# A change to a kernel

A Trainium2 kernel in raw Bass. Each change is traced through the code before it is run; then its result is given, and at the end why.

## The inputs

From the reference program:

~~~python
kernel_name = 'mk_adj_preln_d4_adj_r2_7baa1c'
~~~

The reference program's inputs, by name, type and shape:

~~~text
x: float32 [128, 64, 384]
adj: float32 [128, 64, 64]
L0_gnn_W_left: float32 [2, 384, 384]
L0_gnn_W_right: float32 [2, 384, 384]
L0_gnn_W_lin: float32 [2, 384, 384]
L0_gnn_b_lin: float32 [2, 384]
L0_gnn_ln_a: float32 [2, 384]
L0_gnn_ln_b: float32 [2, 384]
L1_gnn_Wq: float32 [384, 384]
L1_gnn_bq: float32 [384]
L1_gnn_Wk: float32 [384, 384]
L1_gnn_bk: float32 [384]
L1_gnn_Wv: float32 [384, 384]
L1_gnn_bv: float32 [384]
L1_gnn_beta: float32 []
L2_gnn_Wl: float32 [2, 384, 384]
L2_gnn_bl: float32 [2, 384]
L2_gnn_Ws: float32 [2, 384, 384]
L2_gnn_bs: float32 [2, 384]
L2_gnn_Wr: float32 [2, 384, 384]
L2_gnn_br: float32 [2, 384]
L2_gnn_ln_w: float32 [2, 384]
L2_gnn_ln_b: float32 [2, 384]
L3_gnn_Wq: float32 [384, 384]
L3_gnn_Wk: float32 [384, 384]
L3_gnn_Wv: float32 [384, 384]
L3_gnn_bv: float32 [384]
L3_gnn_Wo: float32 [384, 384]
L3_gnn_bo: float32 [384]
~~~

## The kernel

This version passes the check below. Parts that the changes do not touch are left out, as marked.

~~~python
from contextlib import ExitStack
import numpy as np
import concourse.bass as bass
from concourse import mybir
F32 = mybir.dt.float32
F32R = mybir.dt.float32r
ALU = mybir.AluOpType
ACT = mybir.ActivationFunctionType
AX = mybir.AxisListType
P = 128
S = 64
H = 384
C = H // P
B = 128
T = 4
GT = T * P
# ... lines 17 to 22 left out
TEMPER = float(np.sqrt(H))
# ... lines 24 to 27 left out
LN_EPS = 1e-5
OFF_BLOCK = -1e30
(V_L0B0, V_L0B1, V_L0A0, V_L0A1, V_L0N0, V_L0N1, V_BQ, V_BK, V_BV, V_BL0, V_BL1, V_BS0, V_BS1, V_BR0, V_BR1,
 V_G0, V_G1, V_N0, V_N1, V_BV3, V_BO3) = range(21)
K_ID, K_UP, K_LOW, K_SUP, K_OFF = range(5)
PHASES = [
# ... lines 34 to 46 stand in the diff
class Group:
    def __init__(self, turn, p):
        self.turn, self.p = turn, p
    def __add__(self, d):
        return Group(self.turn, self.p + d)
    @property
    def par(self):
        return self.p % 2
    @property
    def index(self):
        return self.turn * 2 + self.p
    @property
    def slot(self):
        return ((self.turn + self.p // 2) % 2) * 2 + self.p % 2
class Steps:
    def __init__(self, sem):
        self.sem, self.per, self.base = sem, 4, LEAD
    def at(self, g, k):
        return g.turn * (2 * self.per) + (g.p * self.per + k + 1 + self.base)
    def next_phase(self):
        self.base += NG * self.per
class Loads:
    def __init__(self, sems):
        self.sems, self.base, self.used = sems, 1, True
    def sem(self, g):
        return self.sems[g.par]
    def at(self, g):
        return g.turn * 16 + 16 * (g.p // 2 + 1 + self.base)
    def next_phase(self):
        self.base += NG // 2 if self.used else 0
def graph_layers(nc, x_in, adj, w_all, v_all, v_cols, beta, masks, x_mid, z_mid, out):
    x_view = [t.rearrange("(g t p) f -> g p t f", p=P, t=T) for t in (x_in, x_mid, z_mid, out)]
# ... lines 79 to 81 left out
    with ExitStack() as ctx:
        def sb(name, shape, dt=F32):
            return ctx.enter_context(nc.sbuf_tensor(name, shape, dt))
        def sem(name):
            return ctx.enter_context(nc.semaphore(name))
# ... lines 87 to 90 left out
        rows = sb("rows", [P, 5, H])
# ... lines 92 to 94 left out
        x_ring = sb("x_ring", [P, 4, T, H])
# ... lines 96 to 109 left out
        psum = ctx.enter_context(nc.psum_tensor("psum", [P, 8, 512], F32))
        pp = [psum[:, b, :] for b in (0, 1)]
# ... lines 112 to 116 left out
        at = [0]
        def take(*shape):
# ... lines 119 to 125 left out
            return view.rearrange(f"p ({' '.join(names)}) -> p {' '.join(names)}",
                                  **dict(zip(names, shape)))
        q_T = take(2, C, GT)
# ... lines 129 to 141 left out
        at[0] = 0
# ... lines 143 to 145 left out
        at[0] = 2 * C * GT
# ... lines 147 to 152 left out
        d_sb = take(2, P)
        d_T = take(2, 2, P)
        junk = take(P)
        c_sb = take(2, H)
        y_sb = take(2, H)
        bstats = take(2, 6)
# ... lines 159 to 165 stand in the diff
        boot, mask_in, par_in = sem("boot"), sem("mask_in"), sem("par_in")
        col_in, w_in, w_split, room_clear = sem("col_in"), sem("w_in"), sem("w_split"), sem("room_clear")
        init_done = sem("init_done")
        A = {n: s.at for n, s in st.items()}
        def done(ins, name):
            return ins.then_inc(st[name].sem, 1)
        def after(eng, name, g, k):
            eng.wait_ge(st[name].sem, A[name](g, k))
        def settle(eng):
            eng.sem_inc(settled, 1)
# ... lines 176 to 179 left out
        def n_parts(ph):
            return ph["wT"] * C + ph["wN"] * T
        def set_per(ph):
            kind = ph["kind"]
            used = "relu hi lo pp evac_n s ex tp " + {
                "gnn": "evac_t aup alt t1 t2 t3 dd dT cx bs ba rp sq dn rc nbb z1 ",
                "gcn": "um nm dd dg dT dT2 cx cc bs ba rp rr vv sq nbb z1 ",
                "att1": "evac_t kxd kxa stt mxr sub sm ri n0 n1 pt av o y xr bm bm2 ",
# ... lines 188 to 194 stand in the diff
                    1 if name in ("ve", "rstd", "nb", "bm", "bm2") else T
            ld["z_in"].used = bool(ph["norm"])
            ld["adj_in2"].used = not kind.startswith("att")
            st["pp"].per = C + n_parts(ph)
            st["evac_n"].per = ph["wN"] * T
            if kind == "gnn":
                st["evac_t"].per = ph["wT"] * C
            if kind.startswith("att"):
                st["evac_t"].per = C
                st["kxd"].per, st["kxa"].per = C - 1, 1
                st["tp"].per = st["pt"].per = C * T
        def end_phase():
            for s in (*st.values(), *ld.values()):
                s.next_phase()
        def reset():
            for s in st.values():
                s.base = LEAD
            for s in ld.values():
# ... lines 213 to 219 left out
        def enter(eng, n):
            if n:
                for par in (0, 1):
                    eng.wait_ge(ld["stored"].sems[par], 16 * ld["stored"].base)
        def sweep(eng, body):
            with eng.Fori(0, LOOP) as turn:
                for p in (0, 1):
                    body(Group(turn, p), True, True)
            body(Group(LOOP, 0), True, False)
            body(Group(LOOP, 1), False, False)
        def evac_of_part(eng, ph, g, j):
            kind = ph["kind"]
# ... lines 232 to 241 stand in the diff
            return 16 * sum(len(p["rows"]) for p in PHASES[:n + 1])
        def w_total(n):
            return sum(len(p["mats"]) for p in PHASES[:n + 1])
        block = ctx.enter_context(nc.Block())
# ... lines 246 to 251 stand in the diff
                sp.dma_start(cols_all[:, i], v_cols[r]).then_inc(col_in, 16)
            for n, ph in phases():
                xs, zs = x_view[0 if n < 2 else 1], x_view[2]
                xd = x_view[3] if n == len(PHASES) - 1 else x_view[1]
                from_z = ph["norm"] is not None
                enter(sp, n)
                def load_x(src, g, index):
                    sp.wait_ge(ld["stored"].sem(g), ld["stored"].at(g + -4))
                    sp.dma_start(x_ring[:, bass.ds(g.slot, 1)].rearrange("p a t f -> p (a t) f"),
                                 src[bass.ds(index, 1)].rearrange("a p t f -> p (a t) f")).then_inc(
                                     ld["x_in"].sem(g), 16)
                def load_z(g, index):
                    after(sp, "pp", g + -1, C - 1)
                    sp.dma_start(z_sb[:], zs[bass.ds(index, 1)].rearrange("a p t f -> p (a t) f")).then_inc(
                        ld["z_in"].sem(g), 16)
                def load_adj(ph, g, index):
                    if ph["kind"].startswith("att"):
                        sp.dma_start(adjc[:, g.par], adjc_view[bass.ds(index, 1)].rearrange(
                            "a p t k -> p (a t) k")).then_inc(ld["adj_in"].sem(g), 16)
                    else:
                        for a in (0, 1):
                            sp.dma_start(adjx[a * S:(a + 1) * S, g.par, :, a * S:(a + 1) * S],
                                         adj_view[bass.ds(index, 1), a].rearrange("z q t k -> q (z t) k")).then_inc(
                                             (ld["adj_in"] if a == 0 else ld["adj_in2"]).sem(g), 16)
                def load_w(n, m):
                    first = w_total(n - 1) + m
                    if first:
                        sp.wait_ge(w_split, 2 * first)
# ... lines 280 to 287 stand in the diff
                for i, r in enumerate(ph["rows"]):
                    sp.dma_start(rows[:, i], v_all[r:r + 1, :].to_broadcast([P, H])).then_inc(par_in, 16)
# ... lines 290 to 301 stand in the diff
                    after(sp, "z1" if ph["first"] else "xb" if ph["kind"] == "att3" else "xr", g, T - 1)
                    dst = zs if ph["first"] else xd
                    sp.dma_start(dst[bass.ds(g.index, 1)].rearrange("a p t f -> p (a t) f"),
                                 x_ring[:, bass.ds(g.slot, 1)].rearrange("p a t f -> p (a t) f")).then_inc(
                                     ld["stored"].sem(g), 16)
                    if two:
                        load_adj(ph, g + 2, (g + 2).index)
                with sp.Fori(0, LOOP - 1) as turn:
                    for p in (0, 1):
                        g = Group(turn, p)
                        body(g, True, True)
                        load_x(xs, g + 4, (g + 4).index)
                nxt = PHASES[n + 1] if n + 1 < len(PHASES) else None
                for k in range(4):
                    g = Group(LOOP - 1 + k // 2, k % 2)
                    if nxt and k == 2:
                        load_w(n + 1, 0)
                        if nxt["norm"]:
                            load_z(g + 2, 0)
                    if nxt and k == 3:
                        for m in range(1, len(nxt["mats"])):
# ... lines 323 to 329 stand in the diff
                sp.wait_ge(ld["stored"].sems[par], 16 * ld["stored"].base)
        @block.gpsimd
        def _(pool):
            for s in st.values():
                pool.sem_inc(s.sem, LEAD)
            for s in ld.values():
# ... lines 336 to 342 left out
            for n, ph in phases():
# ... lines 344 to 350 left out
                if kind.startswith("att"):
                    nc.gpsimd.memset(k_x[:, 1], 0.0).then_inc(room_clear, 1)
                    def shift(g, t):
                        b = t % 2
                        after(pool, "mxr", g, t)
                        if kind == "att3":
# ... lines 357 to 372 left out
                    def body(g, one, two):
                        for t in range(T):
# ... lines 375 to 378 left out
                            if t == 0 and two:
# ... lines 380 to 384 left out
                else:
                    if kind == "gnn":
                        def upper(g, t):
                            if t == 0:
                                pool.wait_ge(ld["adj_in"].sem(g), ld["adj_in"].at(g))
                                pool.wait_ge(ld["adj_in2"].sem(g), ld["adj_in2"].at(g))
                            after(pool, "t1", g, t - 2)
                            done(nc.gpsimd.tensor_tensor(up[:, t % 2], adjx[:, g.par, t], mask[:, K_UP], ALU.mult),
                                 "aup")
                    def root_of(g, t):
                        b = t % 2
                        after(pool, "ba" if kind == "gnn" else "vv", g, t)
                        after(pool, "dn" if kind == "gnn" else "z1", g, t - 2)
                        if kind == "gnn":
                            done(nc.gpsimd.tensor_tensor(root[:, b:b + 1], bmv[:, b, 1:2], halfs[:, 0, 0:1], ALU.pow),
                                 "sq")
                        else:
                            done(nc.gpsimd.tensor_tensor(scl[:, b:b + 1], rden2[:, b:b + 1], halfs[:, 1, 0:1],
                                                         ALU.pow), "sq")
                    def affine(g, t):
                        b = t % 2
                        if ph["second"]:
                            after(pool, "z1", g, t)
                            done(nc.gpsimd.tensor_tensor(y_sb[:, b], y_sb[:, b], rows[:, ph["wN"]], ALU.mult), "m1")
# ... lines 409 to 414 stand in the diff
                        norm_root(Group(0, 1))
                    def body(g, one, two):
                        for t in range(T):
                            if kind == "gnn":
                                for v in tile_at(g, t + 2, one):
                                    upper(*v)
                            root_of(g, t)
                            affine(g, t)
                            if t == 0 and two and not ph["norm"]:
                                norm_root(g + 2)
                    if kind == "gnn":
# ... lines 426 to 429 left out
        def _(pe):
# ... lines 431 to 433 left out
            for n, ph in phases():
                kind = ph["kind"]
                nT, nP = ph["wT"] * C, n_parts(ph)
                enter(pe, n)
                def turn_h(g, first=False):
                    if ph["norm"]:
                        pe.wait_ge(ld["z_in"].sem(g), ld["z_in"].at(g))
                    else:
                        after(pe, "z", g, T - 1)
                    for c in range(C):
                        if c < 2 and not first:
                            evac_of_part(pe, ph, g + -1, nP - 2 + c)
                        elif c == 2:
                            after(pe, "relu", g, 0)
                        for t in range(T):
                            mm = nc.tensor.transpose(pp[bank(g, c)][:, t * P:(t + 1) * P],
                                                     z_sb[:, t, c * P:(c + 1) * P], ident)
                        done(mm, "pp")
                def bank(g, k):
                    return (g.p * st["pp"].per + k) % 2
                def project(g, j):
# ... lines 455 to 458 left out
                    else:
                        evac_of_part(pe, ph, g, j - 2)
                    dst = pp[bank(g, C + j)]
                    k = 0
                    for c in range(C):
                        for wpart, hpart in ((w_hi, h_hi), (w_hi, h_lo), (w_lo, h_hi)):
                            if j < nT:
                                m, oc = divmod(j, C)
                                mm = nc.tensor.matmul(dst, wpart[:, m, c, oc * P:(oc + 1) * P], hpart[:, c, :],
                                                      start=(k == 0), stop=(k == 3 * C - 1))
                            else:
                                m, t = divmod(j - nT, T)
                                mm = nc.tensor.matmul(dst[:, 0:H], hpart[:, c, t * P:(t + 1) * P],
                                                      wpart[:, ph["wT"] + m, c, :],
                                                      start=(k == 0), stop=(k == 3 * C - 1))
                            k += 1
                    done(mm, "pp")
# ... lines 476 to 483 stand in the diff
                            for a in (0, 1):
                                mm = nc.tensor.matmul(
                                    scores[a * S:(a + 1) * S, c * 256:(c + 1) * 256],
                                    q_T[:, g.par, c, t * P + a * S:t * P + (a + 1) * S],
                                    k_x[:, g.par, c, 2 * t + a].rearrange("p h k -> p (h k)"), start=True, stop=True)
                        done(mm, "s")
# ... lines 490 to 498 left out
                    def mix(g, t):
# ... lines 500 to 502 left out
                        after(pe, "olo" if kind == "att3" else "o", g, t - 1)
                        for c in range(C):
                            for j in range(HC):
                                h = c * HC + j
                                mm = nc.tensor.matmul(ob[j * HD:(j + 1) * HD, c * P:(c + 1) * P],
                                                      v_att[:, g.par, t, h * HD:(h + 1) * HD],
# ... lines 509 to 511 left out
                    def finish(g, t):
                        b = t % 2
                        after(pe, "xr", g, t - 1)
# ... lines 515 to 527 left out
                    def body(g, one, two):
# ... lines 529 to 532 left out
                        def ahead(t):
                            for v in tile_at(g, t + 2, one):
                                score(*v)
# ... lines 536 to 550 left out
                else:
                    def score(g, t):
                        b = t % 2
                        sc = scores[:, b * 512:(b + 1) * 512]
                        if kind == "gnn":
                            if t == 0:
                                after(pe, "evac_t", g, nT - 1)
                                pe.wait_ge(ld["adj_in"].sem(g), ld["adj_in"].at(g))
                                pe.wait_ge(ld["adj_in2"].sem(g), ld["adj_in2"].at(g))
# ... lines 560 to 594 left out
                    def body(g, one, two):
# ... lines 596 to 599 left out
                        def ahead(t):
                            for v in tile_at(g, t + 2, one):
                                score(*v)
# ... lines 603 to 625 left out
                if kind.startswith("att"):
                    pe.wait_ge(room_clear, {"att1": 3, "att3": 6}[kind])
# ... lines 628 to 636 left out
        def _(act):
            act.wait_ge(boot, 1)
            for n, ph in phases():
# ... lines 640 to 643 left out
                cols = cols_all[:, COLS.index(ph["cols"][0]):] if ph["cols"] else None
                def normed(g, t):
                    if ph["norm"]:
                        return
                    if t == 0:
                        after(act, "nb", g, 0)
                        after(act, "pp", g + -1, C - 1)
                    settle(act)
                    done(nc.scalar.activation(z_sb[:, t], x_ring[:, bass.ds(g.slot, 1), t].rearrange(
                        "p a f -> p (a f)"), ACT.Identity, bias=negb[:, t:t + 1], scale=rstd[:, t:t + 1]), "z")
                def activate(g, c):
                    after(act, "pp", g, c)
                    if att:
                        after(act, "lo", g + -1, c)
                        dst = h_tmp[:, c]
                    else:
                        dst = h_full[:, g.par, c]
                    src = pp[(g.p * st["pp"].per + c) % 2]
                    if ph["norm"]:
                        ins = nc.scalar.activation(dst, src, ACT.Relu, bias=cols[:, 1, c:c + 1],
                                                   scale=cols[:, 0, c:c + 1])
                    else:
                        ins = nc.scalar.activation(dst, src, ACT.Relu)
# ... lines 667 to 697 stand in the diff
                            done(nc.scalar.activation(p_T[:, c], tp[(C * t + c) % 2], ACT.Identity), "pt")
                    def keep_o(g, t):
                        b = t % 2
                        after(act, "av", g, t)
                        if kind == "att1":
                            after(act, "y", g, t - 2)
                            ins = nc.scalar.activation(o_T[:, b], ob[:, 0:H], ACT.Identity)
                        else:
                            after(act, "y", g, t - 2)
                            ins = nc.scalar.activation(o_hi[:, b], ob[:, 0:H], ACT.Identity)
# ... lines 708 to 745 stand in the diff
                else:
                    def keep_m(g, j):
                        after(act, "pp", g, C + j)
                        src = pp[(g.p * st["pp"].per + C + j) % 2]
                        side, c = divmod(j, C)
                        done(nc.scalar.activation(m_T[:, g.par, c, :, side], src.rearrange("p (t k) -> p t k", k=P),
                                                  ACT.Identity), "evac_t")
                    def exps(g, t):
                        b = t % 2
                        after(act, "dd", g, t - 2)
                        if kind == "gnn":
                            after(act, "t3", g, t)
                            ins = nc.scalar.activation(e_sb[:, b], u_sb[:, b], ACT.Exp, scale=1.0 / TEMPER)
                        else:
                            after(act, "nm", g, t)
                            after(act, "rp", g, t - 2)
                            ins = nc.scalar.activation(e_sb[:, b], u_sb[:, b], ACT.Exp, bias=nmax[:, b:b + 1],
                                                       accum_out=esum[:, b:b + 1])
                        done(ins, "ex")
                    def keep_d(g, t):
                        if kind == "gnn":
                            b = t % 2
                            after(act, "tp", g, t)
                            after(act, "cx", g, t - 2)
                            done(nc.scalar.activation(d_T[:, b, 0], tp[b][:, 0:P], ACT.Identity), "dT")
                    def scaled(g, t):
                        b = t % 2
                        after(act, "nbb", g, t)
                        src = obs[b][:, 0:H] if kind == "gnn" else c_sb[:, b]
                        if ph["first"]:
                            dst = x_ring[:, bass.ds(g.slot, 1), t].rearrange("p a f -> p (a f)")
                            settle(act)
                        else:
                            after(act, "xr", g, t - 2)
                            dst = y_sb[:, b]
# ... lines 781 to 785 left out
                    def body(g, one, two):
                        gnn = kind == "gnn" and one
                        def ahead(t):
                            for v in tile_at(g, t + 2, one):
                                exps(*v)
# ... lines 791 to 833 left out
        def _(dve):
            dve.wait_ge(boot, 1)
            dve.wait_ge(mask_in, 32)
            for n, ph in phases():
# ... lines 838 to 841 left out
                cols = cols_all[:, COLS.index(ph["cols"][0]):] if ph["cols"] else None
                if att:
                    nc.vector.memset(k_x[:, 0], 0.0).then_inc(room_clear, 1)
                    nc.vector.memset(px[:], 0.0).then_inc(room_clear, 1)
                    dve.wait_ge(room_clear, {"att1": 3, "att3": 6}[kind])
                def stats_of(g):
                    if ph["norm"]:
                        return
                    dve.wait_ge(ld["x_in"].sem(g), ld["x_in"].at(g))
# ... lines 851 to 870 left out
                def split(g, c):
                    src = h_tmp[:, c] if att else h_full[:, g.par, c]
                    after(dve, "relu", g, c)
                    if c == 0:
                        after(dve, "pp", g, -1)
                    done(nc.vector.tensor_copy(h_hi[:, c], src), "hi")
                    after(dve, "hi", g, c)
                    done(nc.vector.tensor_tensor(h_lo[:, c], src, h_hi[:, c].bitcast(F32), ALU.subtract), "lo")
                def keep_nat(g, i):
                    m, t = divmod(i, T)
                    k = C + ph["wT"] * C + i
                    after(dve, "pp", g, k)
                    src = pp[(g.p * st["pp"].per + k) % 2][:, 0:H]
                    dst = v_att[:, g.par, t] if att else lin[:, g.par, t] if kind == "gnn" else lin3[:, g.par, m, t]
                    done(nc.vector.tensor_tensor(dst, src, rows[:, m], ALU.add), "evac_n")
# ... lines 886 to 892 left out
                def next_w(g, t, one):
                    if one or n + 1 == len(PHASES):
                        return
                    if t == 0:
                        after(dve, "pp", g, st["pp"].per - 1)
                    for m in range(len(PHASES[n + 1]["mats"])):
                        if min(m, T - 1) == t:
                            split_w(n + 1, m)
                if n == 0:
                    for m in range(len(ph["mats"])):
                        split_w(0, m)
# ... lines 904 to 910 stand in the diff
                            r = slice(j * HD, (j + 1) * HD)
# ... lines 912 to 918 stand in the diff
                    def bias_of(g):
                        dve.wait_ge(ld["adj_in"].sem(g), ld["adj_in"].at(g))
                        if kind == "att1":
                            after(dve, "bm2", g, -1)
                            done(nc.vector.tensor_scalar(biasm[:], adjc[:, g.par], 0.0, MASKED, ALU.is_le, ALU.mult),
                                 "bm")
                            after(dve, "bm", g, 0)
                            done(nc.vector.scalar_tensor_tensor(
                                out=biasc[:, g.par].rearrange("p t k -> p (t k)"),
                                in0=adjc[:, g.par].rearrange("p t k -> p (t k)"), scalar=beta_sb[:, 0:1],
                                in1=biasm[:].rearrange("p t k -> p (t k)"), op0=ALU.mult, op1=ALU.add), "bm2")
                            after(dve, "bm2", g, 0)
                    def soft_a(g, t):
# ... lines 932 to 934 left out
                        bias = biasc if kind == "att1" else adjc
                        after(dve, "s", g, t)
                        after(dve, "n1", g, t - 2)
                        done(nc.vector.scalar_tensor_tensor(
                            out=s_sb[:, b], in0=scores[:, 0:HEADS * S].rearrange("p (h k) -> p h k", k=S),
                            scalar=scale, in1=bias[:, g.par, t].unsqueeze(1).to_broadcast([P, HEADS, S]),
                            op0=ALU.mult, op1=ALU.add), "stt")
                        after(dve, "stt", g, t)
                        done(nc.vector.tensor_reduce(mx[:, b], s_sb[:, b], AX.X, ALU.max), "mxr")
                        if kind == "att3":
# ... lines 945 to 963 left out
                    def low_o(g, t):
                        if kind == "att3":
                            b = t % 2
                            after(dve, "o", g, t)
                            done(nc.vector.tensor_tensor(o_lo[:, b], ob[:, 0:H], o_hi[:, b].bitcast(F32),
                                                         ALU.subtract), "olo")
                    def add_x(g, t):
                        x_t = x_ring[:, bass.ds(g.slot, 1), t].rearrange("p a f -> p (a f)")
                        if t == 0:
                            dve.wait_ge(ld["x_in"].sem(g), ld["x_in"].at(g))
                        after(dve, "y", g, t)
                        done(nc.vector.tensor_tensor(x_t, yb[:, 0:H], x_t, ALU.add), "xr")
                        if kind == "att3":
                            after(dve, "xr", g, t)
                            done(nc.vector.tensor_tensor(x_t, x_t, rows[:, 1], ALU.add), "xb")
                    def parts_of(g):
                        keep_k(g, 0)
                        keep_k(g, 1)
                        for i in range(T):
                            keep_nat(g, i)
                    def body(g, one, two):
                        def ahead_a(t):
                            for v in tile_at(g, t + 2, one):
                                soft_a(*v)
                        def ahead_b(t):
# ... lines 989 to 1006 stand in the diff
                        add_x(g, 1)
                        next_w(g, 1, one)
                        ahead_b(2)
                        if one:
                            keep_nat(g + 1, 0)
# ... lines 1012 to 1015 left out
                        add_x(g, 2)
# ... lines 1017 to 1023 left out
                        if two:
                            for c in range(C):
                                split(g + 2, c)
                        ahead_a(3)
                        add_x(g, 3)
                        next_w(g, 3, one)
                else:
                    def soft_a(g, t):
# ... lines 1032 to 1034 left out
                        if kind == "gnn":
                            done(nc.vector.tensor_tensor(low[:, b], sc[:, 2 * P:3 * P], mask[:, K_LOW], ALU.mult),
                                 "alt")
                            after(dve, "aup", g, t)
                            after(dve, "t3", g, t - 1)
                            done(nc.vector.tensor_tensor(v1, sc[:, 0:P], up[:, b], ALU.mult), "t1")
                            after(dve, "alt", g, t)
                            done(nc.vector.tensor_tensor(v2, sc[:, P:2 * P], low[:, b], ALU.mult), "t2")
# ... lines 1043 to 1045 left out
                            done(nc.vector.tensor_tensor(u_sb[:, b], v1, v2, ALU.add), "t3")
# ... lines 1047 to 1053 left out
                    def soft_b(g, t):
                        b = t % 2
                        if t == 0:
                            dve.wait_ge(ld["adj_in"].sem(g), ld["adj_in"].at(g))
                            dve.wait_ge(ld["adj_in2"].sem(g), ld["adj_in2"].at(g))
# ... lines 1059 to 1075 left out
                            done(nc.vector.tensor_tensor(d_T[:, b, 0], tp[b][:, 0:P], mask[:, K_LOW], ALU.mult), "dT")
                            done(nc.vector.tensor_tensor(d_T[:, b, 1], tp[b][:, 0:P], mask[:, K_SUP], ALU.mult),
                                 "dT2")
                    def ctx_a(g, t):
# ... lines 1080 to 1082 left out
                        src = obs[b][:, 0:H]
                        if kind == "gcn":
# ... lines 1085 to 1089 left out
                            src = c_sb[:, b]
                        after(dve, "ba", g, t - 2)
                        done(nc.vector.bn_stats(bstats[:, b], src), "bs")
                        after(dve, "bs", g, t)
                        after(dve, "nbb", g, t - 2)
                        settle(dve)
                        done(nc.vector.bn_aggr(bmv[:, b], bstats[:, b]), "ba")
                        if kind == "gnn":
                            after(dve, "dn", g, t - 2)
                            done(nc.vector.tensor_scalar(rden[:, b1], dsum[:, b1], 1e-10, 1e-3, ALU.add, ALU.mult),
                                 "rp")
                        else:
                            done(nc.vector.scalar_tensor_tensor(out=rden[:, b1], in0=esum[:, b1], scalar=1e-10,
                                                                in1=dsum[:, b1], op0=ALU.mult, op1=ALU.add), "rp")
                            after(dve, "rp", g, t)
                            after(dve, "sq", g, t - 2)
                            done(nc.vector.tensor_tensor(rden[:, b1], rden[:, b1], rden[:, b1], ALU.mult), "rr")
                            after(dve, "rr", g, t)
                            after(dve, "ba", g, t)
                            done(nc.vector.scalar_tensor_tensor(out=rden2[:, b1], in0=rden[:, b1], scalar=1e-12,
                                                                in1=bmv[:, b, 1:2], op0=ALU.mult, op1=ALU.add), "vv")
                    def ctx_b(g, t):
                        b = t % 2
                        b1 = slice(b, b + 1)
                        after(dve, "sq", g, t)
                        if kind == "gnn":
                            after(dve, "rp", g, t)
                            done(nc.vector.scalar_tensor_tensor(out=den[:, b1], in0=root[:, b1], scalar=UNBIAS,
                                                                in1=rden[:, b1], op0=ALU.mult, op1=ALU.add), "dn")
                            after(dve, "dn", g, t)
                            after(dve, "z1", g, t - 2)
                            done(nc.vector.reciprocal(scl[:, b1], den[:, b1]), "rc")
                            after(dve, "rc", g, t)
                        after(dve, "z1", g, t - 2)
# ... lines 1124 to 1138 stand in the diff
                    def body(g, one, two):
                        nT = ph["wT"] * C
                        def nat(*js):
                            for j in js:
                                if one and j >= nT:
                                    keep_nat(g + 1, j - nT)
# ... lines 1145 to 1153 left out
                        for t in (0, 1):
                            ahead_b(t)
                            ctx_a(g, t)
                            ahead_a(t)
                            nat(3 * t)
                            if two and t:
                                shift_of(g + 2)
# ... lines 1161 to 1168 stand in the diff
                            next_w(g, t, one)
                        ahead_b(2)
                        ctx_a(g, 2)
                        nat(6)
                        ahead_a(2)
# ... lines 1174 to 1180 stand in the diff
                        keep_next(3)
                        nat(*range(9, n_parts(ph)))
                        if two:
                            for c in range(C):
                                split(g + 2, c)
# ... lines 1186 to 1194 stand in the diff
                stats_of(Group(0, 1))
                for c in range(C):
                    split(Group(0, 0), c)
                shift_of(Group(0, 1))
                parts_of(Group(0, 0))
                for c in range(C):
                    split(Group(0, 1), c)
# ... lines 1202 to 1219 left out
def kernel(**inputs):
# ... lines 1221 to 1225 left out
    mats = []
# ... lines 1227 to 1256 left out
~~~

## The check

Each version is built for the chip and then run in the instruction-level simulator with its race detector on. The run must end, and the outputs must be finite and agree with the reference within bounds. A version can fail by a data race, a semaphore race, a deadlock, NaN or inf, wrong values, a read of memory that it has not written, or a refusal by the build. The simulator fills memory that was never written with NaN and refuses most reads of bytes that still belong to an earlier tile.

## Change 1, to the kernel above

~~~diff
--- before.py
+++ after.py
@@ -34,13 +34,13 @@
     dict(kind="gnn", mats=(0, 1, 2), wT=2, wN=1, rows=(V_L0B0,), cols=(), norm=None, first=True, second=False),
     dict(kind="gnn", mats=(3, 4, 5), wT=2, wN=1, rows=(V_L0B1, V_L0A1, V_L0N1), cols=(V_L0A0, V_L0N0), norm=True,
          first=False, second=True),
-    dict(kind="att1", mats=(6, 7, 8), wT=2, wN=1, rows=(V_BV,), cols=(V_BQ, V_BK), norm=None, first=False,
+    dict(kind="att1", mats=(7, 6, 8), wT=2, wN=1, rows=(V_BV,), cols=(V_BK, V_BQ), norm=None, first=False,
          second=False),
     dict(kind="gcn", mats=(9, 10, 11), wT=0, wN=3, rows=(V_BL0, V_BS0, V_BR0), cols=(), norm=None, first=True,
          second=False),
     dict(kind="gcn", mats=(12, 13, 14), wT=0, wN=3, rows=(V_BL1, V_BS1, V_BR1, V_G1, V_N1), cols=(V_G0, V_N0),
          norm=True, first=False, second=True),
-    dict(kind="att3", mats=(15, 16, 17, 18), wT=2, wN=1, rows=(V_BV3, V_BO3), cols=(), norm=None, first=False,
+    dict(kind="att3", mats=(16, 15, 17, 18), wT=2, wN=1, rows=(V_BV3, V_BO3), cols=(), norm=None, first=False,
          second=False),
 ]
 COLS = [r for ph in PHASES for r in ph["cols"]]
@@ -159,7 +159,7 @@
         bmv = take(2, 2)
         (nmax, esum, dsum, diag, rden, rden2, root, den, scl, nscl) = (take(2) for _ in range(10))
         names = ("bn ag ve rstd nb z relu hi lo pp evac_t kxd kxa evac_n s stt mxr absr sub ex sm ri n0 n1 tp pt av o "
-                 "olo y xr xb bm bm2 aup alt t1 t2 t3 um nm dd dg dT dT2 cx cc bs ba rp rr vv sq dn rc nbb z1 m1 m2").split()
+                 "olo y xr xb bm bm2 aup alt t1 t2 t3 um nm dd dg dT dT2 cx cc bs ba rp rr vv sq dn rc nbb z1 m1 m2 m3").split()
         st = {n: Steps(sem(f"{n}_done")) for n in names}
         ld = {n: Loads([sem(f"{n}_even"), sem(f"{n}_odd")]) for n in "x_in z_in adj_in adj_in2 stored".split()}
         settled = sem("settled")
@@ -188,7 +188,7 @@
                 "att3": "evac_t kxd kxa stt mxr sub sm ri n0 n1 pt av o y xr absr rc olo xb ",
             }[kind]
             used += "" if ph["norm"] else "bn ag ve rstd nb z "
-            used += "m1 m2 xr " if ph["second"] else ""
+            used += "m1 m2 m3 xr " if ph["second"] else ""
             used = used.split()
             for name, s in st.items():
                 s.per = 0 if name not in used else C if name in ("relu", "hi", "lo") else \
@@ -232,10 +232,12 @@
             nT = ph["wT"] * C
             if j >= nT:
                 after(eng, "evac_n", g, j - nT)
-            elif kind == "gnn" or j < C:
+            elif kind == "gnn":
                 after(eng, "evac_t", g, j)
-            elif j < 2 * C - 1:
-                after(eng, "kxd", g, j - C)
+            elif j >= C:
+                after(eng, "evac_t", g, j - C)
+            elif j < C - 1:
+                after(eng, "kxd", g, j)
             else:
                 after(eng, "kxa", g, 0)
         def par_total(n):
@@ -246,6 +248,7 @@
         @block.sync
         def _(sp):
             sp.wait_ge(boot, 1)
+            sp.dma_start(x_ring[:, 0], x_view[0][0]).then_inc(ld["x_in"].sem(Group(0, 0)), 16)
             sp.dma_start(mask[:], masks.rearrange("m p f -> p m f")).then_inc(mask_in, 16)
             sp.dma_start(beta_sb[:], beta.to_broadcast([P, 1])).then_inc(mask_in, 16)
             for i, r in enumerate(COLS):
@@ -280,8 +283,7 @@
                     sp.dma_start(w_raw[:], w_view[PHASES[n]["mats"][m]]).then_inc(w_in, 16)
                 if n == 0:
                     load_w(n, 0)
-                    for g in range(2):
-                        sp.dma_start(x_ring[:, g], xs[g]).then_inc(ld["x_in"].sem(Group(0, g)), 16)
+                    load_x(xs, Group(0, 1), 1)
                     for m in range(1, len(ph["mats"])):
                         load_w(n, m)
                 sp.wait_ge(init_done, 2)
@@ -290,12 +292,14 @@
                 if n == 0:
                     load_adj(ph, Group(0, 0), 0)
                     load_adj(ph, Group(0, 1), 1)
-                    for g in (2, 3):
-                        g_ = Group(0, g)
-                        sp.wait_ge(ld["x_in"].sem(g_), ld["x_in"].at(g_ + -2))
-                        sp.dma_start(x_ring[:, g], xs[g]).then_inc(ld["x_in"].sem(g_), 16)
                 if from_z:
                     load_z(Group(0, 1), 1)
+                    for g in (0, 1):
+                        load_x(xs, Group(0, g), g)
+                for g in (2, 3):
+                    g_ = Group(0, g)
+                    sp.wait_ge(ld["x_in"].sem(g_), ld["x_in"].at(g_ + -2))
+                    load_x(xs, g_, g)
                 def body(g, one, two):
                     if from_z and two:
                         load_z(g + 2, (g + 2).index)
@@ -323,7 +327,8 @@
                             load_w(n + 1, m)
                     body(g, k < 3, k < 2)
                     if nxt:
-                        load_x(x_view[0 if n < 1 else 1], g + 4, k)
+                        if k < 2 and not nxt["norm"]:
+                            load_x(x_view[0 if n < 1 else 1], g + 4, k)
                         if k >= 2:
                             load_adj(nxt, g + 2, k - 2)
             for par in (0, 1):
@@ -409,6 +414,15 @@
                             after(pool, "m1", g, t)
                             done(nc.gpsimd.tensor_tensor(y_sb[:, b], y_sb[:, b], rows[:, ph["wN"] + 1], ALU.add),
                                  "m2")
+                            after(pool, "m2", g, t)
+                            settle(pool)
+                            done(nc.gpsimd.tensor_scalar(y_sb[:, b], y_sb[:, b], 0.0, None, ALU.max), "m3")
+                            if t == 0:
+                                pool.wait_ge(ld["x_in"].sem(g), ld["x_in"].at(g))
+                            after(pool, "m3", g, t)
+                            settle(pool)
+                            x_t = x_ring[:, bass.ds(g.slot, 1), t].rearrange("p a f -> p (a f)")
+                            done(nc.gpsimd.tensor_tensor(x_t, y_sb[:, b], x_t, ALU.add), "xr")
                     pool.wait_ge(par_in, par_total(n))
                     if not ph["norm"]:
                         norm_root(Group(0, 0))
@@ -476,8 +490,8 @@
                 if kind.startswith("att"):
                     def score(g, t):
                         if t == 0:
+                            evac_of_part(pe, ph, g, C - 2)
                             evac_of_part(pe, ph, g, C - 1)
-                            evac_of_part(pe, ph, g, 2 * C - 2)
                             evac_of_part(pe, ph, g, 2 * C - 1)
                         after(pe, "stt", g, t - 1)
                         for c in range(C):
@@ -667,31 +681,31 @@
                     done(ins, "relu")
                 if att:
                     def keep_q(g, c):
-                        after(act, "pp", g, C + c)
-                        src = pp[(g.p * st["pp"].per + C + c) % 2]
+                        after(act, "pp", g, 2 * C + c)
+                        src = pp[(g.p * st["pp"].per + 2 * C + c) % 2]
                         if kind == "att1":
-                            ins = nc.scalar.activation(q_T[:, g.par, c], src, ACT.Identity, bias=cols[:, 0, c:c + 1])
+                            ins = nc.scalar.activation(q_T[:, g.par, c], src, ACT.Identity, bias=cols[:, 1, c:c + 1])
                         else:
                             ins = nc.scalar.activation(q_T[:, g.par, c], src, ACT.Identity)
                         done(ins, "evac_t")
                     def keep_k(g):
                         c = C - 1
-                        after(act, "pp", g, 2 * C + c)
-                        src = pp[(g.p * st["pp"].per + 2 * C + c) % 2]
+                        after(act, "pp", g, C + c)
+                        src = pp[(g.p * st["pp"].per + C + c) % 2]
                         for j in range(HC):
                             r = slice(j * HD, (j + 1) * HD)
                             dst = k_x[r, g.par, c, :, j]
                             s3 = src[r].rearrange("p (a k) -> p a k", k=S)
                             if kind == "att1":
-                                ins = nc.scalar.activation(dst, s3, ACT.Identity, bias=cols[r, 1, c:c + 1])
+                                ins = nc.scalar.activation(dst, s3, ACT.Identity, bias=cols[r, 0, c:c + 1])
                             else:
                                 ins = nc.scalar.activation(dst, s3, ACT.Identity)
                         done(ins, "kxa")
                     def exps(g, t):
                         after(act, "sub", g, t)
                         done(nc.scalar.activation(s_sb[:, t % 2], s_sb[:, t % 2], ACT.Exp), "ex")
-                    def keep_p(g, t):
-                        for c in range(C):
+                    def keep_p(g, t, *cs):
+                        for c in cs:
                             after(act, "tp", g, C * t + c)
                             if c == 0:
                                 after(act, "av", g, t - 1)
@@ -708,38 +722,28 @@
                         done(ins, "o")
                     def parts_of(g):
                         act.wait_ge(room_clear, {"att1": 3, "att3": 6}[kind])
+                        keep_k(g)
                         for c in range(C):
                             keep_q(g, c)
-                        keep_k(g)
                     def body(g, one, two):
                         def ahead(t):
                             for v in tile_at(g, t + 1, one):
                                 exps(*v)
-                        keep_p(g, 0)
-                        ahead(0)
-                        if one:
-                            keep_q(g + 1, 0)
-                        keep_o(g, 0)
-                        if one:
-                            keep_q(g + 1, 1)
-                            keep_q(g + 1, 2)
-                        keep_p(g, 1)
-                        ahead(1)
-                        keep_o(g, 1)
-                        if two:
-                            normed(g + 2, 0)
-                            normed(g + 2, 1)
-                        if one:
-                            keep_k(g + 1)
-                        keep_p(g, 2)
-                        ahead(2)
-                        keep_o(g, 2)
-                        if two:
-                            normed(g + 2, 2)
-                            normed(g + 2, 3)
-                        keep_p(g, 3)
-                        ahead(3)
-                        keep_o(g, 3)
+                        for t in range(T):
+                            keep_p(g, t, 0)
+                            ahead(t)
+                            keep_p(g, t, 1, 2)
+                            if t == 1 and one:
+                                keep_q(g + 1, 0)
+                            keep_o(g, t)
+                            if t == 0 and one:
+                                keep_k(g + 1)
+                            if t == 1 and one:
+                                keep_q(g + 1, 1)
+                                keep_q(g + 1, 2)
+                            if t in (1, 2) and two:
+                                normed(g + 2, 2 * t - 2)
+                                normed(g + 2, 2 * t - 1)
                         if two:
                             for c in range(C):
                                 activate(g + 2, c)
@@ -904,7 +908,7 @@
                 if att:
                     scale = SCALE1 if kind == "att1" else SCALE3
                     def keep_k(g, c):
-                        k = 2 * C + c
+                        k = C + c
                         after(dve, "pp", g, k)
                         src = pp[(g.p * st["pp"].per + k) % 2]
                         for j in range(HC):
@@ -912,7 +916,7 @@
                             dst = k_x[r, g.par, c, :, j]
                             s3 = src[r].rearrange("p (a k) -> p a k", k=S)
                             if kind == "att1":
-                                ins = nc.vector.tensor_scalar(dst, s3, cols[r, 1, c:c + 1], None, ALU.add)
+                                ins = nc.vector.tensor_scalar(dst, s3, cols[r, 0, c:c + 1], None, ALU.add)
                             else:
                                 ins = nc.vector.tensor_copy(dst, s3)
                         done(ins, "kxd")
@@ -989,18 +993,18 @@
                             for v in tile_at(g, t + 1, one):
                                 soft_b(*v)
                         ahead_b(0)
+                        if one:
+                            keep_k(g + 1, 0)
                         low_o(g, 0)
+                        if one:
+                            keep_k(g + 1, 1)
                         ahead_a(0)
                         if two:
                             stats_of(g + 2)
                         add_x(g, 0)
                         next_w(g, 0, one)
                         ahead_b(1)
-                        if one:
-                            keep_k(g + 1, 0)
                         low_o(g, 1)
-                        if one:
-                            keep_k(g + 1, 1)
                         ahead_a(1)
                         if two:
                             shift_of(g + 2)
@@ -1124,15 +1128,6 @@
                         after(dve, "ba", g, t)
                         done(nc.vector.scalar_tensor_tensor(out=nscl[:, b1], in0=bmv[:, b, 0:1], scalar=-1.0,
                                                             in1=scl[:, b1], op0=ALU.mult, op1=ALU.mult), "nbb")
-                    def add_x(g, t):
-                        if ph["second"]:
-                            b = t % 2
-                            x_t = x_ring[:, bass.ds(g.slot, 1), t].rearrange("p a f -> p (a f)")
-                            if t == 0:
-                                dve.wait_ge(ld["x_in"].sem(g), ld["x_in"].at(g))
-                            after(dve, "m2", g, t)
-                            done(nc.vector.scalar_tensor_tensor(out=x_t, in0=y_sb[:, b], scalar=0.0, in1=x_t,
-                                                                op0=ALU.max, op1=ALU.add), "xr")
                     def parts_of(g):
                         for i in range(ph["wN"] * T):
                             keep_nat(g, i)
@@ -1161,8 +1156,6 @@
                             ctx_b(g, t)
                             keep_next(t)
                             nat(3 * t + 1)
-                            if t:
-                                add_x(g, 0)
                             nat(3 * t + 2)
                             if two and t == 0:
                                 stats_of(g + 2)
@@ -1174,7 +1167,6 @@
                         ctx_b(g, 2)
                         nat(7)
                         keep_next(2)
-                        add_x(g, 1)
                         next_w(g, 2, one)
                         nat(8)
                         ahead_b(3)
@@ -1186,9 +1178,7 @@
                         ctx_a(g, 3)
                         ahead_a(3)
                         ctx_b(g, 3)
-                        add_x(g, 2)
                         next_w(g, 3, one)
-                        add_x(g, 3)
                 dve.wait_ge(par_in, par_total(n))
                 stats_of(Group(0, 0))
                 shift_of(Group(0, 0))
~~~

### Trace

1. Hunks in order.
 - PHASES: the Q and K matrices swap places in `att1` and `att3`; `cols` becomes `(V_BK, V_BQ)`.
 - `names` and `used`: one new semaphore family `m3`.
 - `evac_of_part`: new mapping of attention parts to `kxd`, `kxa`, `evac_t`.
 - sync engine: the first x load is hoisted; groups 2 and 3 load at each phase start; norm phases load x after `enter`; the tail loads x only for `k < 2` and non-norm.
 - gpsimd `affine`: adds relu (`m3`) and the residual add (`xr`) on `y_sb`, `x_ring`.
 - PE `score`: waits on other parts.
 - ACT: `keep_q` reads part 2C+c, `keep_k` part C+c; `keep_p` is split; the body is reordered.
 - DVE: `keep_k` reads part C+c with bias row 0, earlier in the body; `add_x` of the gnn/gcn branch is removed.

2. Matrix swap. For att1, `project` uses `m, oc = divmod(j, C)`, so j=0..2 uses matrix 7 (K) and j=3..5 matrix 6 (Q). `keep_k` takes pp count C+c = 3..5, which is j=0..2; `keep_q` takes 2C+c = 6..8, j=3..5. Could a bias be crossed? `cols` begins at `COLS.index(V_BK)`, so row 0 is BK and row 1 BQ; `keep_q` uses `cols[:, 1]`, both `keep_k` use row 0. In att3, matrices 17 and 18 keep places 2 and 3. Consistent.

3. `evac_of_part` with C=3: j=0,1 → `kxd` 0,1; j=2 → `kxa` 0; j=3,4,5 → `evac_t` 0,1,2; j≥6 → `evac_n`. Writers: DVE does K parts 0 and 1, ACT does K part 2 and Q. All match. gcn has nT=0, so it always takes the first branch. `score` waits for j=1 (kxd 1, a count that covers kxd 0), j=2 and j=5 (evac_t 2, covering 0 and 1). Every byte of `k_x` and `q_T` for the group is covered.

4. Overwrite of `k_x[:, g.par]` and `q_T`. A write for g+1 follows `pp` of g+1, a matmul issued in PE's queue after the scores of g-1. The Trainium skill's TensorE page says matmuls start and complete in program order, so those reads are over. In `parts_of`, ACT still waits `room_clear` first and DVE waits it before its phase work.

5. Is there a cycle between PE and the reordered evacuations? The middle of PE's attention body is left out, so the test is against what the old consumers already forced.
 - Part j is overwritten by project j+2. Old evacuations: part 0 by ACT before `keep_o(0)`; 1 and 2 after it, before `keep_p(1)`; 3 by DVE before `low_o(1)`; 4 after it; 5 by ACT after `keep_o(1)`.
 - New: part 0 by DVE before `low_o(0)`; 1 after it; 2 by ACT after `keep_o(0)` and before `keep_p(1)`; 3 by ACT after `exps(2)` and before `keep_o(1)`; 4 and 5 after `keep_o(1)` and before `keep_p(2)`.
 
 Each part stays in the same window of tile work.
 - Part 3 now holds back `keep_o(1)`. In att3 it formerly held back `low_o(1)`, on which `finish(1)` depends, so PE must issue part 3 ahead of that point.
 - Part 1 now holds back `soft_a(g,2)`. It formerly held back `keep_p(1)`, so PE issues it before it needs `pt` of tile 1. No cycle shows.

6. `keep_p(g,t,0)`, then `exps(t+1)`, then `keep_p(g,t,1,2)`. Does `exps(t+1)` need tile t's later `pt`? It waits `sub(t+1)`, fed by `mxr(t+1)`; `soft_a(t+1)` runs in `ahead_a(t-1)`, before tile t's add. For t=1 that is `ahead_a(0)`. No dependence on `pt(t,1..2)` appears. The `tp` banks alternate and the per-c counts keep their order. `normed(g+2,...)` follows `keep_q` now; its inputs `nb` and pp of g+1 part C-1 come earlier.

7. x loads. `at` has base 1 and LEAD 16: `Group(0,0)` waits 32. Hoisted load: `x_ring[:, 0]` is slot 0, after `boot`, incrementing the even semaphore once. `load_x(xs, Group(0,1), 1)` waits `stored.at(Group(0,-3))` = 16·(-2+2) = 0; slot 1. Group 2 waits `x_in.at(Group(0,0))` = 32, and stored at p=-2: 16·(-1+2) = 16, the lead. Counts fit.

8. Are any groups lost or doubled at a phase change? Next norm: the tail loads none; phase start loads 0, 1, 2, 3 once. Next non-norm: tail k=0,1 loads 0,1 and phase start 2,3. The Fori supplies 4 onward. `end_phase` adds NG/2 to the base, so the counts continue, and `enter` has waited for all stores, so slots and `x_mid` rows are free. Tail source for n=1 is `x_view[1]`, the same as xs of phase 2. In norm phases the x loads sit behind `load_z(Group(0,1))`, which waits pp part C-1 of group 0; that needs z, hi/lo and relu, not x. No cycle.

9. Pool residual. Chain: m1 → `after m1` → m2 → `after m2` → m3 → `after m3` → xr; each same-engine dependence has a semaphore wait, as the Trainium skill's GPSIMD page demands across cores. The input bytes: `y_sb` from ACT under `z1`; `x_t` from the load under `x_in`, waited at t=0. All operands are SBUF, legal for GpSimd, and the immediate max has the same call form as the DVE `tensor_scalar`. `m3` is in `names` and `used`, so it has a lead and per=T. The maths is the old max then add.

10. Does Pool's extra work close a loop? `scaled(g,t)` waits `xr` t-2, which Pool issues two tiles earlier. `affine(t)` needs `z1(t)`, hence `nbb`, hence `sq(t)` from `root_of`, issued before it on Pool. `x_in(g)` needs earlier stores and, behind `load_z` on SP, `pp` part C-1 of group g or an earlier one. The store waits `xr` T-1, a count requiring all four adds. Closed.

11. Removed DVE `add_x` took away waits on `m2`, `x_in`. What leaned on them? `scl` and `nscl` are guarded by `z1` t-2, `bstats` by `ba`, `bmv` by `nbb` t-2. `c_sb` guards lie in lines left out, but the same `ctx_a` serves the first gcn phase, where `add_x` did nothing and scaled still read `c_sb`. The next phase's reuse of `y_sb` stands behind `enter`, and that of `x_ring` behind `enter` or `load_x`'s own wait on `stored`; both follow stores, which follow `xr`.

12. Weighing. No printed line gives a fault. The riskiest new access is Pool's `x_t` read-modify-write in place, closed by `pool.wait_ge(ld["x_in"].sem(g), ...)` before and the store's `after(sp, ... "xr", g, T - 1)`. The residual doubt is a deadlock with PE's unprinted attention order, which step 5 finds compatible. The forecast is a pass.

Verdict before the run: it passes the check (chance of passing: 77 in 100).

### Result

The version passed the check.

## Why change 1 passed

A near version deadlocked:

~~~text
DeadlockException: Deadlock detected!
simulate(): machine quiescent with 15 timeline(s) still parked — deadlock:
  Core 0: ACT waits for PE, PE waits for ACT.
  The program has branches, so an instruction said to be still to come may never run.
  Core 0: ACT is stuck at I-9223 (Activation, kernel.py:700): pp_done (Sem109) is 466 and must be >= 467. PE I-4090 (Matmult, kernel.py:481) adds 1 on each pass of its loop, and PE is stuck in that loop at I-4135; 207 more instructions would add to it.
  Core 0: PE is stuck at I-4135 (Matmult, kernel.py:532): o_done (Sem127) is 32 and must be >= 33. ACT I-9233 (Activation, kernel.py:718) would add 1, bu
~~~

From that version to this one:

~~~diff
--- before.py
+++ after.py
@@ -734,10 +734,12 @@
                             ahead(t)
                             keep_p(g, t, 1, 2)
+                            if t == 1 and one:
+                                keep_q(g + 1, 0)
+                            keep_o(g, t)
                             if t == 0 and one:
                                 keep_k(g + 1)
-                            keep_o(g, t)
                             if t == 1 and one:
-                                for c in range(C):
-                                    keep_q(g + 1, c)
+                                keep_q(g + 1, 1)
+                                keep_q(g + 1, 2)
                             if t in (1, 2) and two:
                                 normed(g + 2, 2 * t - 2)
~~~

The place most likely to break is the circle between PE and ACT in the attention body. PE issues the next group's projection parts between its tiles. ACT now empties K part 2 and the three Q parts, so each evacuation must stand where PE can already have produced its part.

The line that keeps this right is `keep_o(g, t)` standing ahead of `keep_k(g + 1)` at t = 0. In the near version `keep_k(g + 1)` came first. ACT then waited for a `pp` increment (466, needing 467), while PE waited for `o_done` (32, needing 33). ACT's I-9233 would have added that one, but it came later in its in-order stream than I-9223. Counted from the hunk headers, kernel.py:700 is the `att1` activation in `keep_k`, and kernel.py:718 is the one in `keep_o`. PE's waiting matmul lies in lines left out.

Part 2 also left `pp` after `keep_o(g, 0)` in the kernel before the change, there as `keep_q(g + 1, 2)`, and that order protected it. The diff also moves `keep_q(g + 1, 0)` ahead of `keep_o(g, 1)`, matching the old DVE `keep_k(g + 1, 0)` ahead of `low_o(g, 1)`. Whether that second move was needed alone was not run.

The rule comes from the code and the message: on an in-order engine, a wait must not precede the increment its producer needs.

On a chip. No chip run of this version is shown, and a pass in the simulator leaves that open.

The trace in hindsight. Step 5 decided it, by comparing the window of each part before and after. Its order for PE is inferred: PE's attention body and most of `finish` are left out, so "on which `finish(1)` depends" is a guess. Its argument for part 3 also covers `att3` alone: in `att1` `low_o` does nothing, so there the hold on `keep_o(1)` is new.

Step 8 is false in part: "`enter` has waited for all stores, so slots and `x_mid` rows are free". The tail loads for k = 0 and 1 are issued before the next `enter`; `load_x`'s own wait on `stored.at(g + -4)` guards them.

Step 7's "LEAD 16" is misnamed: `Loads.at` uses no `LEAD`, only a base of 1 that is worth 16; its counts 32, 0 and 16 recompute. Step 8 also lists hi/lo among what `pp` part C-1 needs, but the printed `turn_h` waits for z and relu there, not for hi or lo. Steps 4 and 11 also lean on left-out lines. The pass settles the deadlock doubt of steps 5 and 12 for the simulator.

To carry over. When evacuations of interleaved projection parts move between engines or positions, compare, for each part, which output-producing step it precedes or follows before and after. A part awaited ahead of the increment that PE needs in order to reach it deadlocks.
